# A change to a kernel

A Trainium2 kernel in Tile for eight cores. Each change is traced through the code before it is run; then its result is given, and at the end why.

## The inputs

From the reference program:

~~~python
kernel_name = 'mk_adaln_d1_jaxref_r4_c97d4c'
~~~

The reference program's inputs, by name, type and shape, before any split over the cores:

~~~text
L0_attn_x: bfloat16 [2, 2048, 256]
L0_attn_rms_mix_w: bfloat16 [256]
L0_attn_rms_ffn_w: bfloat16 [256]
L0_attn_Wg: bfloat16 [256, 256]
L0_attn_bg: bfloat16 [256]
L0_attn_Wv: bfloat16 [256, 256]
L0_attn_bv: bfloat16 [256]
L0_attn_Wd: bfloat16 [256, 256]
L0_attn_bd: bfloat16 [256]
L0_attn_W_gate: bfloat16 [768, 256]
L0_attn_W_up: bfloat16 [768, 256]
L0_attn_W_out: bfloat16 [256, 768]
L0_ffn_router_w: bfloat16 [256, 8]
L0_ffn_w1: bfloat16 [8, 256, 704]
L0_ffn_v1: bfloat16 [8, 256, 704]
L0_ffn_w2: bfloat16 [8, 704, 256]
L0_ffn_bias: bfloat16 [256]
L0_c: bfloat16 [2, 256]
L0_wmod: bfloat16 [256, 1536]
~~~

## The kernel

This version passes the check below.

~~~python
import numpy as np
from concourse import bass, mybir
from concourse.libnrt import ArmIdentity, get_dma_mask_from_physical
F32 = mybir.dt.float32
I32 = mybir.dt.int32
BF = mybir.dt.bfloat16
A = mybir.AluOpType
AF = mybir.ActivationFunctionType
ET = mybir.EngineType
X = mybir.AxisListType.X
G8 = [list(range(8))]
C = 160
H = 64
R = C - 2 * H
WIN = ((0, H), (0, H + R), (H, C), (H + R, C))
SELO = (0, 64, 160, 256)
E0 = 3
def input_shard_spec():
    return {"L0_attn_x": ("core_a", ("core_b", "hbm"), None), "L0_c": ("core_a", None)}
def kernel(tc, ins, outs):
    nc = tc.nc
    pid = nc.gpsimd.partition_id()
    onehot = np.zeros((8, 8), np.float32)
    for r in range(8):
        if r % 4:
            onehot[r, r - 1] = 1.0
    onehot_d = nc.inline_tensor(onehot, name="carry_onehot")
    with tc.sbuf_pool(name="sb", bufs=1) as sb, tc.psum_pool(name="ps", bufs=1) as ps, \
            tc.tile_pool(name="dram", bufs=1, space=bass.MemoryType.DRAM) as dram, \
            tc.manual_schedule(engines={ET.PE, ET.Activation, ET.DVE, ET.SP}):
        body(tc, nc, ins, outs, pid, onehot_d, sb, ps, dram)
def body(tc, nc, ins, outs, pid, onehot_d, sb, ps, dram):
    V, S, P, T, Y = nc.vector, nc.scalar, nc.gpsimd, nc.tensor, nc.sync
    x_d = ins["L0_attn_x"]
    LNEXP = "natural_log_exp_and_others"
    def bank(tag, bufs, dt):
        return ps.tile([128, 512 if dt == F32 else 1024], dt, name=tag, tag=tag, bufs=bufs)
    def pH(dt=F32):
        return bank("pH", 4, dt)
    def pA(dt=F32):
        return bank("pA", 2, dt)
    def pY(dt=F32):
        return bank("pY", 2, dt)
    def fl(ap):
        return ap.rearrange("p a b -> p (a b)")
    cols = sb.tile([128, 1, 2], BF, name="cols")
    S.dma_start(out=cols[:, 0, :], in_=ins["L0_c"][0].rearrange("(k p) -> p k", p=128), allow_slow_non_contiguous=True)
    S.preload_act_table_set(LNEXP)
    x = sb.tile([128, 4, 256], BF, name="x")
    Y.dma_start(out=x[:], in_=x_d[0].rearrange("(j p) d -> p j d", p=128))
    wmod = sb.tile([128, 2, 1536], BF, name="wmod", tag="wm")
    wmd = ins["L0_wmod"].rearrange("(k p) n -> p k n", p=128)
    Y.dma_start(out=wmod[:, :, 0:512], in_=wmd[:, :, 0:512])
    wnat = {}
    for n in ("Wd", "Wg", "Wv"):
        wnat[n] = sb.tile([128, 2, 256], BF, name="n_" + n)
        Y.dma_start(out=wnat[n][:], in_=ins["L0_attn_" + n].rearrange("(c p) d -> p c d", p=128))
    names = [None, "L0_attn_rms_mix_w", "L0_attn_rms_ffn_w", "L0_attn_bg", "L0_attn_bv", "L0_attn_bd"]
    prow = sb.tile([10, 128], BF, name="prow")
    for i in range(1, 6):
        Y.dma_start(out=prow[i * 2 - 2:i * 2], in_=ins[names[i]].rearrange("(k p) -> k p", p=128))
    Y.dma_start(out=wmod[:, :, 512:1536], in_=wmd[:, :, 512:1536])
    identb = sb.tile([128, 128], BF, name="identb")
    identf = sb.tile([128, 128], F32, name="identf")
    onesb = sb.tile([128, 128], BF, name="onesb")
    trib = sb.tile([128, 128], BF, name="trib")
    trir = sb.tile([128, 128], BF, name="trir")
    iotar = sb.tile([128, 2, H + R], BF, name="iotar")
    slot = sb.tile([128, 3], F32, name="slot")
    lim = sb.tile([128, 4], F32, name="lim")
    crow = sb.tile([1, 5, 8], BF, name="crow")
    zer = sb.tile([128, 512], F32, name="zer")
    eps5 = sb.tile([128, 1], F32, name="eps5")
    eps6 = sb.tile([128, 1], F32, name="eps6")
    V.memset(eps5[:], 1e-5)
    V.memset(eps6[:], 1e-6)
    V.memset(onesb[:], 1.0)
    V.memset(identb[:], 1.0)
    V.memset(identf[:], 1.0)
    V.memset(trib[:], 1.0)
    V.memset(trir[:], 1.0)
    V.memset(zer[:], 0.0)
    junk = sb.tile([128, 512], BF, name="junk")
    V.memset(junk[:], 0.0)
    P.affine_select(identf[:], identf[:], [[-1, 128]], A.is_equal, 0.0, base=0, channel_multiplier=1)
    P.affine_select(identb[:], identb[:], [[-1, 128]], A.is_equal, 0.0, base=0, channel_multiplier=1)
    ohm = sb.tile([128, 8], F32, name="ohm")
    P.dma_start(out=ohm[:], in_=onehot_d[bass.ds(pid, 1), :].to_broadcast([128, 8]))
    biasb = sb.tile([128, 256], BF, name="biasb")
    P.dma_start(out=biasb[:], in_=ins["L0_ffn_bias"][:].unsqueeze(0).to_broadcast([128, 256]))
    P.affine_select(trib[:], trib[:], [[1, 128]], A.is_gt, 0.0, base=0, channel_multiplier=-1)
    P.affine_select(trir[:], trir[:], [[-1, 128]], A.is_gt, 0.0, base=0, channel_multiplier=1)
    P.iota(iotar[:, 0], [[1, H + R]], base=1, channel_multiplier=0, allow_small_or_imprecise_dtypes=True)
    P.iota(iotar[:, 1], [[-1, H + R]], base=H + R, channel_multiplier=0, allow_small_or_imprecise_dtypes=True)
    P.iota(slot[0:H, 0:1], [[0, 1]], base=1, channel_multiplier=1, allow_small_or_imprecise_dtypes=True)
    P.iota(slot[H:128, 0:1], [[0, 1]], base=H, channel_multiplier=-1, allow_small_or_imprecise_dtypes=True)
    for q in range(4):
        P.iota(slot[q * R:(q + 1) * R, 1:2], [[0, 1]], base=H + 1, channel_multiplier=1, allow_small_or_imprecise_dtypes=True)
        P.iota(slot[q * R:(q + 1) * R, 2:3], [[0, 1]], base=H + R, channel_multiplier=-1, allow_small_or_imprecise_dtypes=True)
    P.memset(lim[:], float(H))
    P.memset(lim[:, 1:3], float(H + R))
    for i, c in enumerate((H, H + R, C, H + R, H)):
        P.memset(crow[:, i, :], -float(c))
    for n in ("W_gate", "W_up"):
        wnat[n] = sb.tile([128, 6, 256], BF, name="n_" + n)
        Y.dma_start(out=wnat[n][:], in_=ins["L0_attn_" + n].rearrange("(c p) d -> p c d", p=128))
    wnat["W_out"] = sb.tile([128, 2, 768], BF, name="n_W_out")
    Y.dma_start(out=wnat["W_out"][:], in_=ins["L0_attn_W_out"].rearrange("(c p) d -> p c d", p=128))
    rwb = sb.tile([128, 2, 8], BF, name="rwb")
    Y.dma_start(out=rwb[:], in_=ins["L0_ffn_router_w"].rearrange("(k p) e -> p k e", p=128))
    w1 = sb.tile([128, 8, 2, 640], BF, name="w1")
    v1 = sb.tile([128, 8, 2, 640], BF, name="v1")
    wvt = sb.tile([128, 8, 2, 128], BF, name="wvt")
    w2 = sb.tile([128, 8, 5, 256], BF, name="w2")
    w2t = sb.tile([128, 8, 256], BF, name="w2t")
    def load_expert(e):
        for wt, n in ((w1, "w1"), (v1, "v1")):
            Y.dma_start(out=wt[:, e], in_=ins["L0_ffn_" + n][e, :, 0:640].rearrange("(k p) f -> p k f", p=128))
        if e % 4 == 0:
            for k in range(2):
                for o, n in ((0, "w1"), (64, "v1")):
                    Y.dma_start(out=wvt[:, e:e + 4, k, o:o + 64], in_=ins["L0_ffn_" + n][e:e + 4, k * 128:(k + 1) * 128, 640:704].rearrange("e p f -> p e f"))
            Y.dma_start(out=w2t[64:128, e:e + 4], in_=ins["L0_ffn_w2"][e:e + 4, 640:704].rearrange("e p d -> p e d"))
        Y.dma_start(out=w2[:, e], in_=ins["L0_ffn_w2"][e, 0:640].rearrange("(k p) d -> p k d", p=128))
    for e in range(E0):
        load_expert(e)
    def warm(n):
        pj = pH()
        for _ in range(n):
            T.matmul(pj[:], lhsT=onesb[:], rhs=junk[:], start=True, stop=True)
    sg0 = sb.tile([128, 2], F32, name="sg0")
    sc = sb.tile([128, 2], BF, name="sc")
    V.tensor_scalar(sg0[:], cols[:, 0, :], -1.0, 80.0, A.mult, A.min)
    S.activation(sg0[:], sg0[:], AF.Exp)
    st1 = sb.tile([128, 4, 6], F32, name="st1")
    mv1 = sb.tile([128, 4, 2], F32, name="mv1")
    rs1 = sb.tile([128, 4], F32, name="rs1")
    nm1 = sb.tile([128, 1], F32, name="nm1")
    z = sb.tile([128, 4, 256], F32, name="z", tag="s0")
    def stats(st, mv, j, src):
        V.bn_stats(st[:, j, :], src)
        V.bn_aggr(mv[:, j, :], st[:, j, :])
    def rstd(rs, mv, a, b):
        S.activation(rs[:, a:b], mv[:, a:b, 1], AF.Ln, bias=eps5[:])
        S.activation(rs[:, a:b], rs[:, a:b], AF.Exp, scale=-0.5)
    def zv(j):
        V.tensor_scalar(z[:, j, :], x[:, j, :], mv1[:, j, 0:1], rs1[:, j:j + 1], A.subtract, A.mult)
    for j in (0, 1):
        V.bn_stats(st1[:, j, :], x[:, j, :])
    for j in (0, 1):
        V.bn_aggr(mv1[:, j, :], st1[:, j, :])
    rstd(rs1, mv1, 0, 2)
    for j in (2, 3):
        V.bn_stats(st1[:, j, :], x[:, j, :])
    V.scalar_tensor_tensor(nm1[:], mv1[:, 0, 0:1], -1.0, rs1[:, 0:1], A.mult, A.mult)
    S.activation(z[:, 0, :], x[:, 0, :], AF.Identity, bias=nm1[:], scale=rs1[:, 0:1])
    for j in (2, 3):
        V.bn_aggr(mv1[:, j, :], st1[:, j, :])
    rstd(rs1, mv1, 2, 4)
    V.tensor_scalar(sg0[:], sg0[:], 1.0, None, A.add)
    V.reciprocal(sg0[:], sg0[:])
    zv(1)
    V.tensor_tensor(sc[:], sg0[:], cols[:, 0, :], A.mult)
    scb = sb.tile([128, 2, 128], BF, name="scb")
    P.tensor_copy(scb[:], sc[:].unsqueeze(2).to_broadcast([128, 2, 128]))
    pm = pY()
    def modcols(a, b):
        for j in range(a, b):
            for k in range(2):
                T.matmul(pm[:, j:j + 1], lhsT=wmod[:, k, j * 128:(j + 1) * 128], rhs=sc[:, k:k + 1], start=(k == 0), stop=(k == 1))
    warm(9)
    modcols(0, 4)
    warm(4)
    zv(2)
    zv(3)
    mod1 = sb.tile([128, 4], F32, name="mod1")
    ca1 = sb.tile([128, 2], F32, name="ca1")
    V.tensor_copy(mod1[:], pm[:, 0:4])
    V.tensor_scalar(ca1[:], mod1[:, 2:4], 1.0, None, A.add)
    sa = mod1[:, 0:2]
    h1T = sb.tile([128, 2, 512], F32, name="h1T", tag="s2")
    sq1 = sb.tile([128, 2, 512], BF, name="sq1", tag="sq")
    ptz = [pA(), pA()]
    for j in range(4):
        for k in range(2):
            T.transpose(ptz[k][:, j * 128:(j + 1) * 128], z[:, j, k * 128:(k + 1) * 128], identf[:])
    for k in range(2):
        S.activation(sq1[:, k, :], ptz[k][:], AF.Square, bias=sa[:, k:k + 1], scale=ca1[:, k:k + 1])
        q = 1 - k
        V.tensor_scalar(h1T[:, q, :], ptz[q][:], ca1[:, q:q + 1], sa[:, q:q + 1], A.mult, A.add)
    wT, ptw = {}, {}
    for n in ("Wd", "Wg", "Wv"):
        wT[n] = sb.tile([128, 2, 256], BF, name="t_" + n)
        ptw[n] = pH(BF)
        for k in range(2):
            for c in range(2):
                T.transpose(ptw[n][:, k * 256 + c * 128:k * 256 + (c + 1) * 128], wnat[n][:, c, k * 128:(k + 1) * 128], identb[:])
    pr1 = pH()
    def ssq(pr, sq):
        for k in range(2):
            T.matmul(pr[:], lhsT=onesb[:], rhs=sq[:, k, :], start=(k == 0), stop=(k == 1))
    rr = sb.tile([128, 512], F32, name="rr")
    def rms(pr):
        S.activation(rr[:], pr[:], AF.Ln, bias=eps6[:], scale=1.0 / 256)
        S.activation(rr[:], rr[:], AF.Exp, scale=-0.5)
    warm(2)
    T.matmul(pr1[:], lhsT=onesb[:], rhs=sq1[:, 0, :], start=True, stop=False)
    T.matmul(pr1[:], lhsT=onesb[:], rhs=sq1[:, 1, :], start=False, stop=True)
    rms(pr1)
    S.preload_act_table_set("sigmoid_and_others")
    colf = sb.tile([128, 6, 2], F32, name="colf")
    ptc = pH(BF)
    T.transpose(ptc[:, 0:10], prow[:], identb[0:10, 0:10])
    for n in ("Wd", "Wg", "Wv"):
        V.tensor_copy(fl(wT[n][:]), ptw[n][:, 0:512])
    V.tensor_copy(fl(colf[:, 1:6, :]), ptc[:, 0:10])
    modcols(4, 12)
    pgb = pY()
    for o in (512, 1280):
        for k in range(2):
            T.matmul(pgb[:, (o > 512) * 256:(o > 512) * 256 + 256], lhsT=scb[:, k, :], rhs=wmod[:, k, o:o + 256], start=(k == 0), stop=(k == 1))
    xn = sb.tile([128, 2, 512], BF, name="xn")
    for k in range(2):
        V.scalar_tensor_tensor(xn[:, k, :], h1T[:, k, :], colf[:, 1, k:k + 1], rr[:], A.mult, A.mult)
    mod2 = sb.tile([128, 8], F32, name="mod2")
    gsrc = sb.tile([128, 512], F32, name="gsrc")
    gt1 = sb.tile([128, 512], F32, name="gt1")
    gab = sb.tile([128, 512], F32, name="gab")
    gcol = sb.tile([128, 3, 2], F32, name="gcol")
    cb1 = sb.tile([128, 2], F32, name="cb1")
    rwx = sb.tile([128, 2, 3, 8], F32, name="rwx")
    rwh = sb.tile([128, 2, 3, 2, 8], BF, name="rwh")
    V.tensor_copy(mod2[:], pm[:, 4:12])
    sbm, ga = mod2[:, 2:4], gcol[:, 2, :]
    def clampg(t, u, src, eng):
        eng.tensor_scalar(t, src, 0.0, -0.5, A.is_ge, A.add)
        eng.tensor_tensor(u, src, t, A.mult)
        eng.tensor_scalar(u, u, 0.125, 4.0, A.max, A.mult)
        eng.tensor_tensor(u, u, t, A.mult)
    def pcol(c):
        return c.unsqueeze(2).to_broadcast([128, 2, 8])
    V.tensor_scalar(cb1[:], mod2[:, 4:6], 1.0, None, A.add)
    clampg(gcol[:, 0, :], gcol[:, 2, :], mod2[:, 0:2], V)
    P.tensor_tensor(rwx[:, :, 1, :], rwb[:], pcol(sbm), A.mult)
    P.tensor_tensor(rwx[:, :, 0, :], rwb[:], pcol(cb1[:]), A.mult)
    P.tensor_tensor(rwx[:, :, 2, :], rwx[:, :, 0, :], pcol(ga), A.mult)
    P.tensor_copy(rwh[:, :, :, 0, :], rwx[:])
    P.tensor_tensor(rwh[:, :, :, 1, :], rwx[:], rwh[:, :, :, 0, :], A.subtract)
    warm(3)
    hloc = sb.tile([128, 2, 512], F32, name="hloc", tag="s0")
    Pc = sb.tile([128, 2, 512], F32, name="Pc", tag="s3")
    av = sb.tile([128, 2, 512], F32, name="av", tag="s1")
    xs = sb.tile([128, 2, 512], F32, name="xs", tag="selT")
    acts = {}
    send = sb.tile([128, 4], F32, name="send")
    for n, m in (("Wd", 0), ("Wd", 1), ("Wg", 0), ("Wv", 0), ("Wg", 1), ("Wv", 1)):
        pg = pH()
        for k in range(2):
            T.matmul(pg[:], lhsT=wT[n][:, k, m * 128:(m + 1) * 128], rhs=xn[:, k, :], start=(k == 0), stop=(k == 1))
        t = sb.tile([128, 512], F32, name="act" + n, tag="act" + n, bufs=2)
        S.activation(t[:], pg[:], AF.Tanh if n == "Wv" else AF.Sigmoid, bias=colf[:, {"Wd": 5, "Wg": 3, "Wv": 4}[n], m:m + 1])
        acts[n, m] = t
        if n == "Wv":
            P.tensor_tensor(xs[:, m, :], acts["Wg", m][:], acts["Wv", m][:], A.mult)
        if (n, m) == ("Wd", 1):
            P.tensor_scalar(av[:, 1, :], t[:], 0.998, 0.001, A.mult, A.add)
    S.preload_act_table_set(LNEXP)
    S.activation(gsrc[:], pgb[:], AF.Copy)
    V.tensor_scalar(av[:, 0, :], acts["Wd", 0][:], 0.998, 0.001, A.mult, A.add)
    for m in range(2):
        V.tensor_tensor_scan(Pc[:, m, :], av[:, m, :], zer[:], 1.0, A.mult, A.add)
    V.tensor_copy(send[:, 0:2], Pc[:, :, 511])
    for m in range(2):
        V.tensor_tensor_scan(hloc[:, m, :], av[:, m, :], xs[:, m, :], 0.0, A.mult, A.add)
    V.tensor_copy(send[:, 2:4], hloc[:, :, 511])
    rec = sb.tile([128, 8, 4], F32, name="rec")
    with tc.collective(replica_groups=G8, shared_outs=[rec[:]], sems=1) as cc:
        inc = cc.remote_dma_broadcast_einops(rec[:], send[:], remote_sem=cc.sems[0], repeat="R p f -> S p R f")
        cc.wait_inc(cc.sems[0], inc, acquire=[rec[:]])
    hh = sb.tile([128, 2, 512], F32, name="hh", tag="s1")
    V.tensor_tensor(hh[:], h1T[:], hloc[:], A.add)
    gaB, gbB = gab[:, 0:256], gab[:, 256:512]
    gbias = sb.tile([128, 256], F32, name="gbias")
    for n in ("W_gate", "W_up"):
        wT[n] = sb.tile([128, 2, 768], BF, name="t_" + n)
        for k in range(2):
            pt = pH(BF)
            for c in range(6):
                T.transpose(pt[:, c * 128:(c + 1) * 128], wnat[n][:, c, k * 128:(k + 1) * 128], identb[:])
            S.activation(wT[n][:, k, :], pt[:, 0:768], AF.Copy)
    woT = sb.tile([128, 6, 264], BF, name="woT")
    wo1 = sb.tile([128, 6, 256], BF, name="wo1", tag="yv")
    for h in range(2):
        pt = pH(BF)
        for f in range(3):
            for c in range(2):
                T.transpose(pt[:, f * 256 + c * 128:f * 256 + (c + 1) * 128], wnat["W_out"][:, c, (h * 3 + f) * 128:(h * 3 + f + 1) * 128], identb[:])
        S.activation(fl(wo1[:, h * 3:h * 3 + 3, :]), pt[:, 0:768], AF.Copy)
    xT = sb.tile([128, 2, 512], BF, name="xT")
    pxt = pH(BF)
    for k in range(2):
        for j in range(4):
            T.transpose(pxt[:, k * 512 + j * 128:k * 512 + (j + 1) * 128], x[:, j, k * 128:(k + 1) * 128], identb[:])
    S.activation(fl(xT[:]), pxt[:], AF.Copy)
    pcs = pH()
    for k in range(2):
        T.matmul(pcs[:, 0:32], lhsT=onesb[:], rhs=rwh[:, k, 0:2].rearrange("p t h e -> p (t h e)"), start=(k == 0), stop=(k == 1))
    pwr = pH()
    for f in range(6):
        for c in range(2):
            T.matmul(pwr[:, f * 16:(f + 1) * 16], lhsT=wnat["W_out"][:, c, f * 128:(f + 1) * 128], rhs=rwh[:, c, 2].rearrange("p h e -> p (h e)"), start=(c == 0), stop=(c == 1))
    csc = sb.tile([128, 2, 8], F32, name="csc")
    wr = sb.tile([128, 6, 8], F32, name="wr")
    hin = sb.tile([128, 2], F32, name="hin")
    ss = sb.tile([128, 2, 8], F32, name="ss")
    sj = sb.tile([128, 2, 8], F32, name="sj")
    x1T = sb.tile([128, 2, 512], F32, name="x1T", tag="s2")
    sq2 = sb.tile([128, 2, 512], BF, name="sq2", tag="sq")
    V.memset(rec[:, 4, 0:2], 0.0)
    for m in range(2):
        V.tensor_tensor_scan(ss[:, m, :], rec[:, :, m], rec[:, :, 2 + m], 0.0, A.mult, A.add)
    V.tensor_tensor(sj[:], ss[:], ohm[:].unsqueeze(1).to_broadcast([128, 2, 8]), A.mult)
    V.reduce_sum(hin[:], sj[:], X)
    V.tensor_copy(w1[:, E0, 0, 0:2], hin[:])
    for e in range(E0, 8):
        load_expert(e)
    for m in range(2):
        V.scalar_tensor_tensor(x1T[:, m, :], Pc[:, m, :], hin[:, m:m + 1], hh[:, m, :], A.mult, A.add)
        S.activation(sq2[:, m, :], x1T[:, m, :], AF.Square)
    clampg(gt1[:], gab[:], gsrc[:], V)
    P.tensor_tensor(woT[:, 0:3, 0:256], wo1[:, 0:3, :], gaB.unsqueeze(1).to_broadcast([128, 3, 256]), A.mult)
    P.tensor_tensor(woT[:, 3:6, 0:256], wo1[:, 3:6, :], gaB.unsqueeze(1).to_broadcast([128, 3, 256]), A.mult)
    P.tensor_tensor(gbias[:], gbB, biasb[:], A.mult)
    pr2 = pH()
    ssq(pr2, sq2)
    rms(pr2)
    S.preload_act_table_set("silu_and_others")
    px = [(pA, pY)[j // 2]() for j in range(4)]
    for j in range(4):
        T.matmul(px[j][:, 0:256], lhsT=identb[:], rhs=x[:, j, :], start=True, stop=False)
        for k in range(2):
            for h in range(2):
                T.matmul(px[j][:, 256:264], lhsT=xT[:, k, j * 128:(j + 1) * 128], rhs=rwh[:, k, 0, h], start=False, stop=False)
    warm(4)
    xn2 = sb.tile([128, 2, 512], BF, name="xn2")
    for k in range(2):
        V.scalar_tensor_tensor(xn2[:, k, :], x1T[:, k, :], colf[:, 2, k:k + 1], rr[:], A.mult, A.mult)
    y1 = sb.tile([128, 2, 2, 512], BF, name="y1", tag="s3")
    for k in range(2):
        S.activation(y1[:, 0, k, :], x1T[:, k, :], AF.Identity, scale=ga[:, k:k + 1])
    V.reduce_sum(csc[:], pcs[:, 0:32].rearrange("p (t h e) -> p t e h", t=2, h=2), X)
    V.reduce_sum(wr[:], pwr[:, 0:96].rearrange("p (f h e) -> p f e h", f=6, h=2), X)
    V.tensor_scalar(csc[:, 0, :], csc[:, 0, :], -1.0, None, A.mult)
    V.tensor_copy(woT[:, :, 256:264], wr[:])
    for k in range(2):
        V.scalar_tensor_tensor(y1[:, 1, k, :], x1T[:, k, :], ga[:, k:k + 1], y1[:, 0, k, :], A.mult, A.subtract)
    hid = sb.tile([128, 6, 512], BF, name="hid")
    for f in range(6):
        pgt, pup = pH(), pH()
        for pt, n in ((pgt, "W_gate"), (pup, "W_up")):
            for k in range(2):
                T.matmul(pt[:], lhsT=wT[n][:, k, f * 128:(f + 1) * 128], rhs=xn2[:, k, :], start=(k == 0), stop=(k == 1))
        sg = sb.tile([128, 512], F32, name="sg", tag="actWd", bufs=2)
        S.activation(sg[:], pgt[:], AF.Silu)
        V.tensor_tensor(hid[:, f, :], sg[:], pup[:], A.mult)
    S.preload_act_table_set(LNEXP)
    for j in range(4):
        tk = slice(j * 128, (j + 1) * 128)
        for k in range(2):
            T.matmul(px[j][:, k * 128:(k + 1) * 128], lhsT=y1[:, 0, k, tk], rhs=identb[:], start=False, stop=False)
            for h, w in ((0, 0), (0, 1), (1, 0)):
                T.matmul(px[j][:, 256:264], lhsT=y1[:, h, k, tk], rhs=rwh[:, k, 0, w], start=False, stop=False)
    for j in range(4):
        for f in range(6):
            T.matmul(px[j][:, 0:264], lhsT=hid[:, f, j * 128:(j + 1) * 128], rhs=woT[:, f, :], start=False, stop=(f == 5))
    warm(5)
    st2 = sb.tile([128, 4, 6], F32, name="st2")
    mv2 = sb.tile([128, 4, 2], F32, name="mv2")
    rs2 = sb.tile([128, 4], F32, name="rs2")
    nm2 = sb.tile([128, 4], F32, name="nm2")
    lg = sb.tile([128, 4, 8], F32, name="lg")
    m8 = sb.tile([128, 4, 8], F32, name="m8")
    z2b = sb.tile([128, 4, 256], BF, name="z2b")
    x2b = sb.tile([128, 4, 256], F32, name="x2b", tag="s0")
    def r_bn(j):
        V.bn_stats(st2[:, j, :], px[j][:, 0:256])
    def r_ag(j):
        V.bn_aggr(mv2[:, j, :], st2[:, j, :])
        rstd(rs2, mv2, j, j + 1)
    def r_u(j):
        V.scalar_tensor_tensor(lg[:, j, :], csc[:, 0, :], mv2[:, j, 0:1], px[j][:, 256:264], A.mult, A.add)
    def r_nm(j):
        V.scalar_tensor_tensor(nm2[:, j:j + 1], mv2[:, j, 0:1], -1.0, rs2[:, j:j + 1], A.mult, A.mult)
    def r_lg(j):
        V.scalar_tensor_tensor(lg[:, j, :], lg[:, j, :], rs2[:, j:j + 1], csc[:, 1, :], A.mult, A.add)
    def r_z(j):
        S.activation(z2b[:, j, :], px[j][:, 0:256], AF.Identity, bias=nm2[:, j:j + 1], scale=rs2[:, j:j + 1])
    r_bn(0)
    r_ag(0)
    r_bn(1)
    r_u(0)
    r_nm(0)
    r_ag(1)
    r_z(0)
    r_bn(2)
    r_lg(0)
    r_u(1)
    r_nm(1)
    r_ag(2)
    r_z(1)
    V.max(m8[:, 0, :], lg[:, 0, :])
    r_bn(3)
    r_lg(1)
    r_u(2)
    r_ag(3)
    r_nm(2)
    r_lg(2)
    r_u(3)
    V.max(m8[:, 1, :], lg[:, 1, :])
    V.max(m8[:, 2, :], lg[:, 2, :])
    r_lg(3)
    r_z(2)
    V.max(m8[:, 3, :], lg[:, 3, :])
    Mb = sb.tile([128, 4, 8], BF, name="Mb")
    pg_ = sb.tile([128, 2, 8, 4], F32, name="pg_")
    ex = sb.tile([128, 4, 8], F32, name="ex")
    Z = sb.tile([128, 4], F32, name="Z")
    V.tensor_tensor(Mb[:], lg[:], m8[:, :, 1:2].to_broadcast([128, 4, 8]), A.is_ge)
    V.scalar_tensor_tensor(nm2[:, 3:4], mv2[:, 3, 0:1], -1.0, rs2[:, 3:4], A.mult, A.mult)
    r_z(3)
    V.tensor_tensor(ex[:], lg[:], m8[:, :, 0:1].to_broadcast([128, 4, 8]), A.subtract)
    pp = pH()
    T.matmul(pp[:, 0:16], lhsT=trib[:], rhs=fl(Mb[:, 0:2]), start=True, stop=False)
    T.matmul(pp[:, 16:32], lhsT=trir[:], rhs=fl(Mb[:, 2:4]), start=False, stop=False)
    T.matmul(pp[:, 8:16], lhsT=onesb[:], rhs=Mb[:, 0, :], start=False, stop=False)
    T.matmul(pp[:, 16:24], lhsT=onesb[:], rhs=Mb[:, 3, :], start=False, stop=True)
    pcn = pH()
    T.matmul(pcn[:, 0:40], lhsT=onesb[0:1, :], rhs=fl(crow[:]), start=True, stop=False)
    for j, (c0, c1) in enumerate(((0, 3), (1, 3), (2, 4), (2, 5))):
        T.matmul(pcn[:, c0 * 8:c1 * 8], lhsT=onesb[:], rhs=Mb[:, j, :].unsqueeze(1).to_broadcast([128, c1 - c0, 8]), start=False, stop=(j == 3))
    warm(1)
    S.activation(ex[:], ex[:], AF.Exp)
    S.preload_act_table_set("gelu_and_others")
    posv = pg_[:, 0].rearrange("p e j -> p j e")
    gatev = pg_[:, 1].rearrange("p e j -> p j e")
    V.scalar_tensor_tensor(posv, pp[:, 0:32].rearrange("p (j e) -> p j e", j=4), 1.0, Mb[:], A.add, A.mult)
    sel = sb.tile([128, 8, 320], BF, name="sel", tag="wm")
    def mksel(e):
        for j, (a, b) in enumerate(WIN):
            i0 = 0 if j < 3 else R
            V.tensor_scalar(sel[:, e, SELO[j]:SELO[j] + b - a], iotar[:, j // 2, i0:i0 + b - a], pg_[:, 0, e, j:j + 1], None, A.is_equal)
    def gather(pg, hs, k, e, i, n):
        o = pg[:, i * C:(i + n) * C].rearrange("p (e c) -> p e c", e=n)
        for j, a, b in ((1, 0, H + R), (2, H, H + R), (2, H + R, C), (0, 0, H), (3, H + R, C)):
            so = SELO[j] + a - WIN[j][0]
            T.matmul(o[:, :, a:b], lhsT=z2b[:, j, k * 128:(k + 1) * 128], rhs=sel[:, e:e + n, so:so + b - a], start=(j == 1), stop=(j == 3))
        S.activation(hs[:, k, i:i + n, :], o, AF.Identity, bias=sbm[:, k:k + 1], scale=cb1[:, k:k + 1])
    def hsp():
        return sb.tile([128, 2, 2, C], BF, name="hs", tag="hs", bufs=2)
    hs = hsp()
    mksel(0)
    for k in range(2):
        gather(pH(), hs, k, 0, 0, 1)
    mksel(1)
    for j in range(4):
        S.activation(x2b[:, j, :], px[j][:, 0:256], AF.Copy)
    ftot = sb.tile([128, 8], F32, name="ftot")
    V.tensor_scalar(ftot[:], pcn[:, 16:24], 0.0, None, A.is_gt)
    V.reduce_sum(Z[:], ex[:], X)
    V.reciprocal(Z[:], Z[:])
    V.tensor_tensor(ex[:], ex[:], Mb[:], A.mult)
    V.tensor_tensor(gatev, ex[:], Z[:].unsqueeze(2).to_broadcast([128, 4, 8]), A.mult)
    over = sb.tile([128, 8, 4], F32, name="over")
    ov2 = sb.tile([128, 8, 4], F32, name="ov2")
    V.scalar_tensor_tensor(ov2[:], pg_[:, 0], float(H), ftot[:].unsqueeze(2).to_broadcast([128, 8, 4]), A.is_gt, A.mult)
    V.tensor_tensor(over[:], pg_[:, 0], lim[:].unsqueeze(1).to_broadcast([128, 8, 4]), A.is_gt)
    V.tensor_tensor(over[:], over[:], ov2[:], A.max)
    P.tensor_tensor(over[:], over[:], pg_[:, 1], A.mult)
    P.tensor_tensor(pg_[:, 1], pg_[:, 1], over[:], A.subtract)
    vmax = sb.tile([128, 9], F32, name="vmax")
    cnt = sb.tile([128, 9], I32, name="cnt")
    V.reduce_max(vmax[:, 1:9], pcn[:, 0:40].rearrange("p (c e) -> p e c", c=5), X)
    V.reduce_max(vmax[:, 0:1], vmax[:, 1:9], X)
    V.tensor_scalar(cnt[:], vmax[:], 0.0, None, A.max)
    ptp = pA()
    T.transpose(ptp[0:64, 0:128], pg_[:].rearrange("p t e j -> p (t e j)"), identf[:])
    pgT = sb.tile([64, 128], BF, name="pgT")
    V.tensor_copy(pgT[:], ptp[0:64, 0:128])
    scr = dram.tile([2, 8, 512], BF, name="scr")
    Y.dma_start(out=scr[:].rearrange("t e (j p) -> (t e j) p", j=4), in_=pgT[:])
    def bcast(s):
        t = sb.tile([128, 2, 256], BF, name="pgB", tag="pgB", bufs=6)
        if s < 8:
            for h in range(2):
                Y.dma_start(out=t[h * H:(h + 1) * H], in_=scr[:, s, h * 256:(h + 1) * 256].unsqueeze(0).to_broadcast([H, 2, 256]))
        else:
            for q in range(4):
                Y.dma_start(out=t[q * R:(q + 1) * R], in_=scr[:, (s - 8) * 4 + q, 128:384].unsqueeze(0).to_broadcast([R, 2, 256]))
        return t
    order = [0, 1, 2, 3, 8, 4, 5, 6, 7, 9]
    pgB = {s: bcast(s) for s in order}
    for j in range(4):
        P.tensor_tensor(x2b[:, j, :], x2b[:, j, :], gbias[:], A.add)
    selT = sb.tile([128, 10, 256], BF, name="selT", tag="selT")
    yv = sb.tile([128, 10, 256], BF, name="yv", tag="yv")
    acc = [pA(), pY()]
    accj = [acc[j // 2][:, (j % 2) * 256:(j % 2) * 256 + 256] for j in range(4)]
    he = {}
    def up(e, half):
        pw, pv = pH(), pH()
        for i in range(3):
            f = half * 3 + i
            for pt, wt in ((pw, w1), (pv, v1)) if f < 5 else ((pw, wvt),):
                for k in range(2):
                    lhsT = wt[:, e, k, f * 128:f * 128 + 128] if f < 5 else wvt[:, e, k, :]
                    T.matmul(pt[:, i * C:(i + 1) * C], lhsT=lhsT, rhs=hs[:, k, e % 2, :], start=(k == 0), stop=(k == 1))
        gl = sb.tile([128, 3 * C], BF, name="gl", tag="gl", bufs=3)
        n = (3 - half) * C
        S.activation(gl[:, 0:n], pw[:, 0:n], AF.Gelu)
        if half:
            S.activation(gl[64:128, n:n + C], pw[0:64, n:n + C], AF.Gelu)
        return pw, pv, gl
    def mul(e, half, pw, pv, gl):
        n = (3 - half) * C
        g3, p3 = (t[:, 0:n].rearrange("p (f c) -> p f c", c=C) for t in (gl, pv))
        V.tensor_tensor(he[e][:, half * 3:half * 3 + 3 - half, 0:C], g3, p3, A.mult)
        if half:
            V.tensor_tensor(he[e][64:128, 5, 0:C], gl[64:128, n:n + C], pw[64:128, n:n + C], A.mult)
    def down(e):
        pt = pY()
        for f in range(6):
            for h in range(2):
                c = h * (H + R)
                o = pt[h * H:(h + 1) * H, 0:256]
                if f < 5:
                    T.matmul(o, lhsT=he[e][:, f, c:c + H], rhs=w2[:, e, f, :], start=(f == 0), stop=False, tile_position=(0, h * H))
                else:
                    T.matmul(o, lhsT=he[e][64:128, 5, c:c + H], rhs=w2t[64:128, e, :], start=False, stop=True, tile_position=(64, h * H))
        return pt
    def downr(g, pt):
        for f in range(6):
            for q in range(4):
                e = g * 4 + q
                o = pt[q * R:(q + 1) * R, 0:256]
                if f < 5:
                    T.matmul(o, lhsT=he[e][:, f, H:H + R], rhs=w2[:, e, f, :], start=(f == 0), stop=False, tile_position=(0, q * 32))
                else:
                    T.matmul(o, lhsT=he[e][64:128, 5, H:H + R], rhs=w2t[64:128, e, :], start=False, stop=True, tile_position=(64, q * 32))
        return pt
    def ev(s, pt):
        V.tensor_tensor(yv[:, s, :], pt[:, 0:256], gbB, A.mult)
    def mkT(s):
        for o, n, c in ((0, 256, 0),) if s < 8 else ((0, 128, 1), (128, 128, 2)):
            P.tensor_scalar(selT[:, s, o:o + n], pgB[s][:, 0, o:o + n], slot[:, c:c + 1], None, A.is_equal)
        P.tensor_tensor(selT[:, s, :], selT[:, s, :], pgB[s][:, 1, :], A.mult)
    def comb(s):
        if s < 8:
            for j in (0, 3, 1, 2):
                a, o = j // 2 * H, j % 2 * 128
                T.matmul(accj[j], lhsT=selT[a:a + H, s, o:o + 128], rhs=yv[a:a + H, s, :], start=(s == 0 and j in (0, 3)), stop=False)
        else:
            for j in (1, 2):
                T.matmul(accj[j], lhsT=selT[:, s, (j - 1) * 128:j * 128], rhs=yv[:, s, :], start=False, stop=(s == 9))
    for s in order:
        mkT(s)
    def overflow():
        h2f = sb.tile([128, 2, 512], BF, name="h2f", tag="sq")
        for k in range(2):
            pt = pH(BF)
            for j in range(4):
                T.transpose(pt[:, j * 128:(j + 1) * 128], z2b[:, j, k * 128:(k + 1) * 128], identb[:])
            S.activation(h2f[:, k, :], pt[:, 0:512], AF.Identity, bias=sbm[:, k:k + 1], scale=cb1[:, k:k + 1])
        hef = [sb.tile([128, 2, 512], BF, name="hef", tag=t, bufs=2) for t in ("actWd", "actWg", "actWv")]
        gf = sb.tile([128, 512], BF, name="gf", tag="rr")
        yo = sb.tile([128, 256], F32, name="yo", tag="s1")
        w2s = sb.tile([128, 256], BF, name="w2s")
        with tc.For_i(0, 8) as e, tc.If(nc.values_load(cnt[0:1, bass.ds(e + 1, 1)], min_val=0, max_val=512) > 0):
            es = bass.ds(e, 1)
            V.tensor_copy(w2s[64:128], w2t[64:128, es, :].squeeze(1))
            for f in range(6):
                pw, pv = pH(), pH()
                for pt, wt in ((pw, w1), (pv, v1)) if f < 5 else ((pw, wvt),):
                    for k in range(2):
                        a = f * 128 if f < 5 else 0
                        T.matmul(pt[:], lhsT=wt[:, es, k, a:a + 128].squeeze(1), rhs=h2f[:, k, :], start=(k == 0), stop=(k == 1))
                o = hef[f // 2][:, f % 2, :]
                if f < 5:
                    S.activation(gf[:], pw[:], AF.Gelu)
                    V.tensor_tensor(o, gf[:], pv[:], A.mult)
                else:
                    S.activation(gf[64:128], pw[0:64], AF.Gelu)
                    V.tensor_tensor(o[64:128], gf[64:128], pw[64:128], A.mult)
            for j in range(4):
                pt = pH()
                for f in range(6):
                    a = 0 if f < 5 else 64
                    T.matmul(pt[:, 0:256], lhsT=hef[f // 2][a:128, f % 2, j * 128:(j + 1) * 128], rhs=w2[:, es, f, :].squeeze(1) if f < 5 else w2s[64:128], start=(f == 0), stop=(f == 5))
                V.tensor_tensor(yo[:], pt[:, 0:256], gbB, A.mult)
                V.tensor_tensor(yo[:], yo[:], over[:, es, j].to_broadcast([128, 256]), A.mult)
                V.tensor_tensor(x2b[:, j, :], x2b[:, j, :], yo[:], A.add)
    for e in range(8):
        he[e] = sb.tile([128, 6, C], BF, name="he", tag="he", bufs=6)
        u0 = up(e, 0)
        if e == 0:
            for k in range(2):
                gather((pA, pY)[k](), hs, k, 1, 1, 1)
        elif e < 6:
            if e != 3 and e != 5:
                hs_n = hsp()
            gather(pA(), hs_n, (0, 0, 0, 1, 0, 1)[e], (0, 2, 4, 4, 6, 6)[e], 0, 2)
        mul(e, 0, *u0)
        if e:
            pd = down(e - 1)
        for i in ((2, 3), (4, 5), (6,), (7,))[e] if e < 4 else ():
            mksel(i)
        if e:
            ev(e - 1, pd)
        if e == 5:
            pd8 = downr(0, pA())
        if e == 1:
            gather(pA(), hs_n, 1, 2, 0, 2)
        if e > 1:
            comb(e - 2)
        u1 = up(e, 1)
        mul(e, 1, *u1)
        if e == 5:
            ev(8, pd8)
        if e % 2:
            hs = hs_n
    comb(6)
    comb(8)
    n_max = nc.values_load(cnt[0:1, 0:1], min_val=0, max_val=512)
    with tc.If(n_max > 0):
        overflow()
    pd = down(7)
    ev(7, pd)
    pd = downr(1, pA())
    ev(9, pd)
    comb(7)
    dst = sb.tile([128, 8, 4, 256], BF, name="dst", tag="w1")
    mine = sb.tile([128, 4, 256], BF, name="mine")
    o = outs[0].rearrange("b (q j p) d -> p (b q) j d", j=4, p=128)
    comb(9)
    for j in range(4):
        V.tensor_tensor(mine[:, j, :], accj[j], x2b[:, j, :], A.add)
    with tc.collective(replica_groups=G8, shared_outs=[dst[:]], sems=4) as cc:
        for arm in tc.SwitchCoreId([ET.Pool], n=256):
            base = int(arm) - int(arm) % 8
            chip = [ArmIdentity(base + i, n=256) for i in range(8)]
            peers = {a.logical % 8: a.pa for a in chip}
            r, t = arm.logical % 8, peers[0]
            if r:
                for j in range(4):
                    cc.remote_dma(dst[:, r, j], mine[:, j], remote_sem=cc.sems[j], pid=t.pnc, routing_id=t.rid,
                                  dma_engine_mask=get_dma_mask_from_physical(arm.pa.phys, t.phys))
            else:
                cc.wait_entry_barrier(synchronizes=[dst[:]])
                tot = sum(bin(get_dma_mask_from_physical(peers[q].phys, t.phys)).count("1") for q in range(1, 8))
                for j in range(4):
                    cc.wait_inc(cc.sems[j], tot, acquire=[dst[:, 1:8, j]])
    ypid = Y.partition_id()
    Y.dma_start(out=o[:, 0], in_=mine[:], cond=(ypid == 0))
    for j in range(4):
        Y.dma_start(out=o[:, 1:8, j], in_=dst[:, 1:8, j], cond=(ypid == 0))
~~~

## The check

Each version is built for the chip and then run in the instruction-level simulator with its race detector on. The run must end, and the outputs must be finite and agree with the reference within bounds. A version can fail by a data race, a semaphore race, a deadlock, NaN or inf, wrong values, a read of memory that it has not written, or a refusal by the build. The simulator fills memory that was never written with NaN and refuses most reads of bytes that still belong to an earlier tile. Tile gives a tile its slot at its first write; tiles of one tag take their slots in the order in which the code first writes them, while other ready work may be reordered; a deadlock over slots is found when the kernel is built.

## Change 1, to the kernel above

~~~diff
--- before.py
+++ after.py
@@ -113,6 +113,10 @@
     wvt = sb.tile([128, 8, 2, 128], BF, name="wvt")
     w2 = sb.tile([128, 8, 5, 256], BF, name="w2")
     w2t = sb.tile([128, 8, 256], BF, name="w2t")
+    heb = [sb.tile([128, 6, C], BF, name="heb%d" % i) for i in range(6)]
+    for t in heb:
+        P.memset(t[0:64, 5, :], 0.0)
+    P.memset(w2t[0:64], 0.0)
     def load_expert(e):
         for wt, n in ((w1, "w1"), (v1, "v1")):
             Y.dma_start(out=wt[:, e], in_=ins["L0_ffn_" + n][e, :, 0:640].rearrange("(k p) f -> p k f", p=128))
@@ -504,8 +508,8 @@
     selT = sb.tile([128, 10, 256], BF, name="selT", tag="selT")
     yv = sb.tile([128, 10, 256], BF, name="yv", tag="yv")
     acc = [pA(), pY()]
-    accj = [acc[j // 2][:, (j % 2) * 256:(j % 2) * 256 + 256] for j in range(4)]
-    he = {}
+    accj = [acc[(j + 1) // 2 % 2][:, (j // 2) * 256:(j // 2) * 256 + 256] for j in range(4)]
+    he = {e: heb[e % 6] for e in range(8)}
     def up(e, half):
         pw, pv = pH(), pH()
         for i in range(3):
@@ -526,27 +530,21 @@
         V.tensor_tensor(he[e][:, half * 3:half * 3 + 3 - half, 0:C], g3, p3, A.mult)
         if half:
             V.tensor_tensor(he[e][64:128, 5, 0:C], gl[64:128, n:n + C], pw[64:128, n:n + C], A.mult)
+    def w2f(e, f):
+        return w2[:, e, f, :] if f < 5 else w2t[:, e, :]
     def down(e):
-        pt = pY()
+        pt = (pY, pA)[e % 2]()
         for f in range(6):
             for h in range(2):
                 c = h * (H + R)
-                o = pt[h * H:(h + 1) * H, 0:256]
-                if f < 5:
-                    T.matmul(o, lhsT=he[e][:, f, c:c + H], rhs=w2[:, e, f, :], start=(f == 0), stop=False, tile_position=(0, h * H))
-                else:
-                    T.matmul(o, lhsT=he[e][64:128, 5, c:c + H], rhs=w2t[64:128, e, :], start=False, stop=True, tile_position=(64, h * H))
-        return pt
-    def downr(g, pt):
+                T.matmul(pt[h * H:(h + 1) * H, 0:256], lhsT=he[e][:, f, c:c + H], rhs=w2f(e, f), start=(f == 0), stop=(f == 5), tile_position=(0, h * H))
+        ev(e, pt)
+    def downr(g):
+        pt = (pY, pA)[g]()
         for f in range(6):
             for q in range(4):
-                e = g * 4 + q
-                o = pt[q * R:(q + 1) * R, 0:256]
-                if f < 5:
-                    T.matmul(o, lhsT=he[e][:, f, H:H + R], rhs=w2[:, e, f, :], start=(f == 0), stop=False, tile_position=(0, q * 32))
-                else:
-                    T.matmul(o, lhsT=he[e][64:128, 5, H:H + R], rhs=w2t[64:128, e, :], start=False, stop=True, tile_position=(64, q * 32))
-        return pt
+                T.matmul(pt[q * R:(q + 1) * R, 0:256], lhsT=he[g * 4 + q][:, f, H:H + R], rhs=w2f(g * 4 + q, f), start=(f == 0), stop=(f == 5), tile_position=(0, q * R))
+        ev(8 + g, pt)
     def ev(s, pt):
         V.tensor_tensor(yv[:, s, :], pt[:, 0:256], gbB, A.mult)
     def mkT(s):
@@ -555,12 +553,12 @@
         P.tensor_tensor(selT[:, s, :], selT[:, s, :], pgB[s][:, 1, :], A.mult)
     def comb(s):
         if s < 8:
-            for j in (0, 3, 1, 2):
+            for j in (0, 2, 1, 3):
                 a, o = j // 2 * H, j % 2 * 128
-                T.matmul(accj[j], lhsT=selT[a:a + H, s, o:o + 128], rhs=yv[a:a + H, s, :], start=(s == 0 and j in (0, 3)), stop=False)
+                T.matmul(accj[j], lhsT=selT[a:a + H, s, o:o + 128], rhs=yv[a:a + H, s, :], start=(s == 0 and j in (0, 2)), stop=(s == 7 and j == 3))
         else:
             for j in (1, 2):
-                T.matmul(accj[j], lhsT=selT[:, s, (j - 1) * 128:j * 128], rhs=yv[:, s, :], start=False, stop=(s == 9))
+                T.matmul(accj[j], lhsT=selT[:, s, (j - 1) * 128:j * 128], rhs=yv[:, s, :], start=False, stop=(s == 9 and j == 2))
     for s in order:
         mkT(s)
     def overflow():
@@ -598,50 +596,66 @@
                 V.tensor_tensor(yo[:], pt[:, 0:256], gbB, A.mult)
                 V.tensor_tensor(yo[:], yo[:], over[:, es, j].to_broadcast([128, 256]), A.mult)
                 V.tensor_tensor(x2b[:, j, :], x2b[:, j, :], yo[:], A.add)
-    for e in range(8):
-        he[e] = sb.tile([128, 6, C], BF, name="he", tag="he", bufs=6)
-        u0 = up(e, 0)
-        if e == 0:
-            for k in range(2):
-                gather((pA, pY)[k](), hs, k, 1, 1, 1)
-        elif e < 6:
-            if e != 3 and e != 5:
-                hs_n = hsp()
-            gather(pA(), hs_n, (0, 0, 0, 1, 0, 1)[e], (0, 2, 4, 4, 6, 6)[e], 0, 2)
-        mul(e, 0, *u0)
-        if e:
-            pd = down(e - 1)
-        for i in ((2, 3), (4, 5), (6,), (7,))[e] if e < 4 else ():
-            mksel(i)
-        if e:
-            ev(e - 1, pd)
-        if e == 5:
-            pd8 = downr(0, pA())
-        if e == 1:
-            gather(pA(), hs_n, 1, 2, 0, 2)
-        if e > 1:
-            comb(e - 2)
-        u1 = up(e, 1)
-        mul(e, 1, *u1)
-        if e == 5:
-            ev(8, pd8)
-        if e % 2:
-            hs = hs_n
-    comb(6)
+    def expert(e, *between):
+        for half in range(2):
+            u = up(e, half)
+            if half < len(between):
+                between[half]()
+            mul(e, half, *u)
+    def pair(p, k):
+        gather((pA, pY)[k](), hs_n, k, 2 * p, 0, 2)
+    def second():
+        for k in range(2):
+            gather((pA, pY)[k](), hs, k, 1, 1, 1)
+    expert(0, second)
+    mksel(2)
+    mksel(3)
+    hs_n = hsp()
+    expert(1, lambda: pair(1, 0), lambda: pair(1, 1))
+    hs = hs_n
+    mksel(4)
+    mksel(5)
+    hs_n = hsp()
+    expert(2)
+    expert(3, lambda: pair(2, 0), lambda: pair(2, 1))
+    hs = hs_n
+    mksel(6)
+    mksel(7)
+    down(0)
+    down(1)
+    hs_n = hsp()
+    expert(4)
+    expert(5, lambda: pair(3, 0), lambda: pair(3, 1))
+    hs = hs_n
+    comb(0)
+    comb(1)
+    down(2)
+    down(3)
+    downr(0)
+    expert(6)
+    comb(2)
+    comb(3)
     comb(8)
+    down(4)
+    down(5)
+    expert(7)
+    comb(4)
+    comb(5)
+    down(6)
     n_max = nc.values_load(cnt[0:1, 0:1], min_val=0, max_val=512)
     with tc.If(n_max > 0):
         overflow()
-    pd = down(7)
-    ev(7, pd)
-    pd = downr(1, pA())
-    ev(9, pd)
+    down(7)
+    comb(6)
     comb(7)
+    downr(1)
     dst = sb.tile([128, 8, 4, 256], BF, name="dst", tag="w1")
     mine = sb.tile([128, 4, 256], BF, name="mine")
     o = outs[0].rearrange("b (q j p) d -> p (b q) j d", j=4, p=128)
+    for j in (0, 3):
+        V.tensor_tensor(mine[:, j, :], accj[j], x2b[:, j, :], A.add)
     comb(9)
-    for j in range(4):
+    for j in (1, 2):
         V.tensor_tensor(mine[:, j, :], accj[j], x2b[:, j, :], A.add)
     with tc.collective(replica_groups=G8, shared_outs=[dst[:]], sems=4) as cc:
         for arm in tc.SwitchCoreId([ET.Pool], n=256):
@@ -650,15 +664,15 @@
             peers = {a.logical % 8: a.pa for a in chip}
             r, t = arm.logical % 8, peers[0]
             if r:
-                for j in range(4):
+                for j in (0, 3, 1, 2):
                     cc.remote_dma(dst[:, r, j], mine[:, j], remote_sem=cc.sems[j], pid=t.pnc, routing_id=t.rid,
                                   dma_engine_mask=get_dma_mask_from_physical(arm.pa.phys, t.phys))
             else:
                 cc.wait_entry_barrier(synchronizes=[dst[:]])
                 tot = sum(bin(get_dma_mask_from_physical(peers[q].phys, t.phys)).count("1") for q in range(1, 8))
-                for j in range(4):
+                for j in (0, 3, 1, 2):
                     cc.wait_inc(cc.sems[j], tot, acquire=[dst[:, 1:8, j]])
     ypid = Y.partition_id()
     Y.dma_start(out=o[:, 0], in_=mine[:], cond=(ypid == 0))
-    for j in range(4):
+    for j in (0, 3, 1, 2):
         Y.dma_start(out=o[:, 1:8, j], in_=dst[:, 1:8, j], cond=(ypid == 0))
~~~

### Trace

1. Hunks in order.
 - `heb`: six [128,6,160] BF tiles, rows 0:64 of f=5 zeroed by Pool; `w2t[0:64]` zeroed by Pool.
 - `accj`: new map from token block j to banks `acc[0]` (pA) and `acc[1]` (pY). `he` becomes a fixed map e % 6.
 - `down`/`downr`: the f=5 step takes all 128 partitions, all at row tile 0; banks alternate pY/pA; `ev` moves inside.
 - `comb`: order (0,2,1,3), new start and stop terms.
 - Expert loop unrolled into `expert`, `pair`, `second`, with moved `mksel`, `down`, `comb`.
 - Tail: `mine` for j=0,3 before `comb(9)`; sends, waits and stores in order 0,3,1,2.

2. Space. The old tag `he` held 6 × 6·160·2 = 6 × 1920 B; `heb0..heb5` hold the same 11520 B. No growth.

3. Does the padded K=128 step read unwritten bytes? `he[e][:, f, c:c + H]` at f=5 reads rows 0:64, written by `P.memset(t[0:64, 5, :], 0.0)`. Rows 64:128 come from `mul` with half=1. `he[e][:, half * 3:half * 3 + 3 - half, 0:C]` covers f=0..2, then f=3..4, so the zeros survive reuse of the tile. The weight rows 0:64 come from `P.memset(w2t[0:64], 0.0)`, and rows 64:128 from the DMA. The added products are 0·0. Both operands start at partition 0 in SBUF. Values are right.

4. Reuse of `heb`: expert 6 writes heb[0], expert 7 heb[1]. Their readers are `down(0)`, `down(1)` and `downr(0)`, all issued before `expert(6)`. Tile's tracking makes the DVE write wait for those PE reads, and none of them waits on expert 6. `downr(1)` reads heb[4], heb[5], heb[0], heb[1], holding experts 4 to 7. Closed.

5. Gather slots. Tag `hs` has two slots. Pair 0 is read by experts 0,1; pair 1 is written in expert 1; pair 2 takes pair 0's slot in expert 3, after expert 1's `up` calls; pair 3 takes pair 1's slot in expert 5, after expert 3's. Selections: `mksel(2)`, `mksel(3)` precede expert 1, 4 and 5 precede expert 3, 6 and 7 precede expert 5. `second` fills hs[:,k,1] from `mksel(1)` before `up(1,0)`. The closures read `hs` and `hs_n` at call time, after their assignments.

6. PSUM slots: can PE and DVE wait in a ring? pA and pY have two slots each. `acc` takes one of each at its first write, in `comb(0)`, after pair 3 and after down(0), down(1). From there one of each remains; down(2) takes pY, down(3) pA, downr(0) pY. Each release is an `ev` issued directly after its own matmuls. pH has four: `up` takes two, and `mul` frees them before the second next `up`. No ring appears.

7. `accj` by hand, `acc[(j + 1) // 2 % 2]` at column (j//2)·256:
 j=0: acc[0], columns 0. j=1: acc[1], columns 0. j=2: acc[1], columns 256. j=3: acc[0], columns 256.
 Flags in `comb(0)`: j=0 starts acc[0] and j=2 starts acc[1]; j=1 and j=3 then find clear bits and overwrite. No start follows in either bank, so the sums are numerically right.

8. Which row tile writes which bank? `a, o = j // 2 * H, j % 2 * 128`, with operands `selT[a:a + H, ...]` and `yv[a:a + H, ...]`: K=64 at partition 0 for j=0,1 and at partition 64 for j=2,3. In issue order:
 j=0: rows 0–63, acc[0]
 j=2: rows 64–127, acc[1]
 j=1: rows 0–63, acc[1]
 j=3: rows 64–127, acc[0]
 So each bank is written from both row tiles. In the removed map, `acc[j // 2]` put j=0,1 (rows 0) in acc[0] and j=2,3 (rows 64) in acc[1], one row tile per bank.

9. Is there an order between j=2 and j=1? Both write acc[1], all four quadrants (M=128), 256 fp32 columns. They are adjacent on PE and use disjoint row groups. The Trainium skill (PSUM) states that different row tiles cannot access one bank at the same time, that software must keep them apart, and that two such TensorE writes into one bank × quadrant raise the collision at four or more columns. The tensor engine page has matmuls on different row groups run concurrently, starts about 4 ns apart. j=1 waits only for j=0's row group; j=2 began just after j=0, so its tail can still be writing acc[1]. Completion in program order does not prevent overlap of the two streams.

10. Does Tile add the order? Between two TensorE instructions it leaves queue order only, which does not suffice across row tiles. No semaphore, full-height matmul or other instruction stands between j=2 and j=1. The same pattern recurs at `comb(0)` j=3 (rows 64, acc[0]) followed by `comb(1)` j=0 (rows 0, acc[0]), and in comb(2)/comb(3) and comb(4)/comb(5). This suspicion stays open as a fault.

11. Does the new `down` have it too? Every matmul is now K=128 at row 0; h and q differ only in column tiles, hence in quadrants. `comb(8)` and `comb(9)` are K=128 as well. Clean.

12. Tail. `mine` for j=0,3 reads acc[0], which `comb(9)` does not touch (j=1,2 are in acc[1]). `downr(1)` uses the other pA slot. The DVE reads wait for comb(7). Semaphores stay indexed by j on both sides, so the reorder changes no count. Overflow uses pH and SBUF tags already free at that point; `acc` stays live across it.

13. Weighing. Zero padding, tile reuse, slots, flags and the tail hold. The one fault is the new bank map of `accj` with `comb`: row tiles 0 and 64 write one bank back to back with nothing ordering them, first at `comb(0)`, j=2 then j=1, and on every schedule, since PE order is fixed. The uncertainty is whether the detector models concurrency of row tiles; if it does not, the numbers are right and the version would pass. The forecast is a PSUM bank conflict.

Verdict before the run: it fails with a data race (chance of passing: 37 in 100).

### Result

The version failed with a data race.

~~~text
concourse.bass_interp.WorkerRaceCondition: Worker process crashed during simulation: 1 (exit code 1), 2 (exit code 1), 3 (exit code 1), 4 (exit code 1), 5 (exit code 1), 6 (exit code 1), 7 (exit code 1), 8 (exit code 1)
Worker 1 raised bass_rust.PsumBankConflict: PSUM bank conflict (core 0): PE WRITE(pY_875) and the earlier PE WRITE(pY_875) both use PSUM bank 1, partitions 0-31, and nothing orders them: the earlier instruction is PE instruction #929 and engine PE is only synchronized with PE instructions through #861. PSUM collision: two Tensor Engine matmuls from different row tiles (stationary operands at SBUF partitions 64 and 0, tiling mode 64x128) write the same PSUM bank quadrant (partitions 0-127 and 0-127) without ordering. The PE array runs different row tiles of one tiling mode concurrently; on trn2 [cut]
Prior Instruction I-1214 :  PE Matmult out=[dt.float32@pY_875_set+256:[[512, 128], [1, 256]]] in=[dt.bfloat16@yv_873_set+163840:[[2560, 64], [1, 256]], dt.bfloat16@selT_872_set+163840:[[2560, 64], [1, 128]]] start_tensor_calc=True stop_tensor_calc=False tile_size=(64, 128) tile_position=(64, 0) ldweights=False  layer=timed_kernel
Current Instruction I-1215 :  PE Matmult out=[dt.float32@pY_875_set:[[512, 128], [1, 256]]] in=[dt.bfloat16@yv_873_set:[[2560, 64], [1, 256]], dt.bfloat16@selT_872_set+128:[[2560, 64], [1, 128]]] start_tensor_calc=False stop_tensor_calc=False tile_size=(64, 128) tile_position=(0, 0) ldweights=False  layer=timed_kernel
Prior Instruction Traceback:
File "kernel.py", line 31, in kernel
body(tc, nc, ins, outs, pid, onehot_d, sb, ps, dram)
File "kernel.py", line 630, in body
comb(0)
File "kernel.py", line 558, in comb
T.matmul(accj[j], lhsT=selT[a:a + H, s, o:o + 128], rhs=yv[a:a + H, s, :], start=(s == 0 and j in (0, 2)), stop=(s == 7 and 
~~~

## Trying a fix

Steps 8 to 10 found it: I-1214 (`comb(0)`, j=2, row tile 64) and I-1215 (j=1, row tile 0) both write `pY_875`, bank 1. The repair gives each row tile its own bank; `acc[j // 2]` does, across all `comb` calls. The stops follow the new banks.

~~~diff
--- before.py
+++ after.py
@@ -509,5 +509,5 @@
     yv = sb.tile([128, 10, 256], BF, name="yv", tag="yv")
     acc = [pA(), pY()]
-    accj = [acc[(j + 1) // 2 % 2][:, (j // 2) * 256:(j // 2) * 256 + 256] for j in range(4)]
+    accj = [acc[j // 2][:, (j % 2) * 256:(j % 2) * 256 + 256] for j in range(4)]
     he = {e: heb[e % 6] for e in range(8)}
     def up(e, half):
@@ -556,8 +556,8 @@
             for j in (0, 2, 1, 3):
                 a, o = j // 2 * H, j % 2 * 128
-                T.matmul(accj[j], lhsT=selT[a:a + H, s, o:o + 128], rhs=yv[a:a + H, s, :], start=(s == 0 and j in (0, 2)), stop=(s == 7 and j == 3))
+                T.matmul(accj[j], lhsT=selT[a:a + H, s, o:o + 128], rhs=yv[a:a + H, s, :], start=(s == 0 and j in (0, 2)), stop=(s == 7 and j in (1, 3)))
         else:
             for j in (1, 2):
-                T.matmul(accj[j], lhsT=selT[:, s, (j - 1) * 128:j * 128], rhs=yv[:, s, :], start=False, stop=(s == 9 and j == 2))
+                T.matmul(accj[j], lhsT=selT[:, s, (j - 1) * 128:j * 128], rhs=yv[:, s, :], start=False, stop=(s == 9))
     for s in order:
         mkT(s)
~~~

Blocks 0 and 1 now use row tile 0 and acc[0]; blocks 2 and 3 use row tile 64 and acc[1]. The starts at j=0 and j=2 still open each bank once. New risk: the early `mine` reads share banks with `comb(9)`, which must wait for them and then accumulate after a stop. Tile tracks the bank and the written bits remain set. Slots are unchanged, so a second hidden fault is the larger doubt. Chance of passing: 84 in 100.

The patched version stopped with an error in the simulator.

~~~text
concourse.bass_interp.WorkerFailure: Worker process crashed during simulation: 1 (exit code 1), 2 (exit code 1), 3 (exit code 1), 4 (exit code 1), 5 (exit code 1), 6 (exit code 1), 7 (exit code 1), 8 (exit code 1)
Worker 1 raised RuntimeError: I-1603: start=False matmul into pA_874 outside an open accumulation group in that PSUM bank (none started, already stopped, or the data belongs to another group): missing start=True?
(The other workers' errors are in this exception's `raised`, and on stderr.)
~~~

### A second try, on top of the first

The first fault is gone: the run passes `comb(0)` without the PSUM conflict. The patch fell short in its stop flags. I-1603 is a `start=False` matmul into `pA_874` outside an open group. `comb(7)` issues j=0, 2, 1, 3, and the added `j in (1, 3)` stops acc[0] at j=1 and acc[1] at j=3. `comb(9)` then writes j=1 and j=2 with `start=False`, into closed groups; j=1, in the pA bank, comes first. Only `comb(9)` may stop, once per bank. Both banks therefore stay open up to it, and the early `mine` reads of j=0 and j=3 would fall inside open groups. They now follow `comb(9)`; they were early only because acc[0] ended at `comb(7)`. The order 0, 3, 1, 2 of adds, sends, waits and stores stays.

~~~diff
--- before.py
+++ after.py
@@ -556,5 +556,5 @@
             for j in (0, 2, 1, 3):
                 a, o = j // 2 * H, j % 2 * 128
-                T.matmul(accj[j], lhsT=selT[a:a + H, s, o:o + 128], rhs=yv[a:a + H, s, :], start=(s == 0 and j in (0, 2)), stop=(s == 7 and j in (1, 3)))
+                T.matmul(accj[j], lhsT=selT[a:a + H, s, o:o + 128], rhs=yv[a:a + H, s, :], start=(s == 0 and j in (0, 2)), stop=False)
         else:
             for j in (1, 2):
@@ -653,8 +653,6 @@
     mine = sb.tile([128, 4, 256], BF, name="mine")
     o = outs[0].rearrange("b (q j p) d -> p (b q) j d", j=4, p=128)
-    for j in (0, 3):
-        V.tensor_tensor(mine[:, j, :], accj[j], x2b[:, j, :], A.add)
     comb(9)
-    for j in (1, 2):
+    for j in (0, 3, 1, 2):
         V.tensor_tensor(mine[:, j, :], accj[j], x2b[:, j, :], A.add)
     with tc.collective(replica_groups=G8, shared_outs=[dst[:]], sems=4) as cc:
~~~

Each bank now opens at its first matmul of `comb(0)`, stays open through `comb(8)` and `comb(7)`, and closes once in `comb(9)`, j=1 for acc[0] and j=2 for acc[1], as in the passing kernel. Every `mine` read follows the close. No slot, semaphore count or buffer size changes. What remains is the tail beyond I-1603, which no run of this version has reached; its sends and waits stay indexed by j. Chance of passing: 93 in 100.

The patched version passed the check.

The pass confirms one bank per row tile, with one stop per bank in `comb(9)`; the patched version was not run on a chip. The patch cures the conflict. It gives up the early `mine` adds for j=0 and 3, which under the changed map read a bank that `comb(9)` does not write. Under the restored map `comb(9)` writes both banks. That move is not proven necessary: no run tested such reads in an open group. The first forecast's "accumulate after a stop" was refused by the simulator.

## Why change 1 failed

The deciding rule is on the PSUM page of the Trainium skill: different row tiles may not write one bank quadrant at the same time, and software must order them. Before the change, `acc[j // 2]` gave each row tile its own bank.

A chip would be harmed by the original fault: that page gives error 1004 for two such writes at four or more fp32 columns, and these have 256.

The first try's second fault has another rule: here the simulator refuses a `start=False` matmul in bank quadrants whose group has been stopped, with no new one started. By the same page `last_mm` changes nothing on trn2, so a chip would still accumulate there.

The trace in hindsight. Steps 8 to 10 decided it, and the first run named the forecast pair. The result settles the doubt in step 13: the detector does model row tiles running concurrently. Step 10's further pairs were not reached by the failing run; by the same rule they are likely conflicts, and comb(6)/comb(7), also adjacent, belong with them. The map mends them all. Steps 3 to 6 are supported by the patched version, which keeps the padding, the fixed `heb` tiles and the unrolled loop and passed in the simulator. Step 12 rests on `comb(9)` leaving acc[0] alone; with the restored map it writes both banks, so stops and early reads had to be checked again. The first try did note that `comb(9)` would accumulate after a stop, but took that for safe because the written bits remain set.

To carry over. When a change remaps accumulators to PSUM banks, list for each K<128 matmul the start partition of its stationary operand beside its output bank: two row tiles of one tiling mode must not write one bank quadrant with nothing but queue order between them, even at disjoint columns. Then list the last matmul into each bank quadrant, and place the stop there.
